# Earlier fill of the second key buffer's constant rows and faster sending of stacked queries in the cross-attention pipeline

A Trainium2 kernel in raw Bass, reviewed for correctness before it was run.

## The reference

~~~python
import numpy as np
import jax
import jax.numpy as jnp
def _softmax(x, axis=-1):
    return jax.nn.softmax(x, axis=axis)
def _gelu(x):
    return jax.nn.gelu(x, approximate=True)
def _silu(x):
    return jax.nn.silu(x)
def _sigmoid(x):
    return jax.nn.sigmoid(x)
def _layernorm(x, axis=-1, eps=1e-05):
    m = jnp.mean(x, axis=axis, keepdims=True)
    v = jnp.var(x, axis=axis, keepdims=True)
    return (x - m) / jnp.sqrt(v + eps)
def _scatter_add(tgt, idx, src, axis=0):
    return tgt.at[idx].add(src)
def _segment_sum(src, seg, n):
    return jax.ops.segment_sum(src, seg, n)
kernel_name = 'mk_perceiver_d1_seqx_r4_9be328'
def setup_inputs(seed: int=0):
    np.random.seed(seed)
    _w = jnp.asarray
    def _rec_inputs():
        import jax
        import jax.numpy as jnp
        _rk = jax.random.key(seed)
        x = 7.22e-05 + 1 * jax.random.normal(jax.random.fold_in(_rk, 1), (16, 64, 256), jnp.float32)
        _lenS = 64 - jax.random.randint(jax.random.fold_in(_rk, 7), (16,), 0, max(1, 64 // 4) + 1, jnp.int32)
        _lenS2 = 1601 - jax.random.randint(jax.random.fold_in(_rk, 8), (16,), 0, max(1, 1601 // 4) + 1, jnp.int32)
        _ctx_1024P = jax.random.normal(jax.random.fold_in(_rk, 11), (16, 16, 256), jnp.float32)
        _ctx_1024c = jax.random.dirichlet(jax.random.fold_in(_rk, 511), 0.3 * jnp.ones((16,), jnp.float32), (16, 1601))
        _ctx_1024t = jnp.einsum('bsk,bkd->bsd', _ctx_1024c, _ctx_1024P)
        _ctx_1024t = _ctx_1024t * jax.lax.rsqrt(jnp.mean(jnp.square(_ctx_1024t)) + 1e-12) * 0.953939
        ctx_1024 = 4.13588e-05 + 0.999923 * (_ctx_1024t + 0.3 * jax.random.normal(jax.random.fold_in(_rk, 611), (16, 1601, 256), jnp.float32))
        return (x, ctx_1024)
    x, ctx_1024 = _rec_inputs()
    def _L0_xattn_setup():
        import jax, jax.numpy as jnp
        import numpy as np
        D_MODEL = 256
        H = 16
        D_K = D_MODEL // H
        key = jax.random.key(seed)
        ks = jax.random.split(key, 11)
        B, S = (4, 512)
        scale = 1.0 / np.sqrt(D_MODEL)
        return {'Q': jax.random.normal(ks[0], (B, S, D_MODEL), jnp.float32), 'K': jax.random.normal(ks[1], (B, S, D_MODEL), jnp.float32), 'V': jax.random.normal(ks[2], (B, S, D_MODEL), jnp.float32), 'Wq': jax.random.normal(ks[3], (D_MODEL, D_MODEL), jnp.float32) * scale, 'bq': jnp.zeros((D_MODEL,), jnp.float32), 'Wk': jax.random.normal(ks[4], (D_MODEL, D_MODEL), jnp.float32) * scale, 'bk': jnp.zeros((D_MODEL,), jnp.float32), 'Wv': jax.random.normal(ks[5], (D_MODEL, D_MODEL), jnp.float32) * scale, 'bv': jnp.zeros((D_MODEL,), jnp.float32), 'Wo': jax.random.normal(ks[6], (D_MODEL, D_MODEL), jnp.float32) * scale, 'bo': jnp.zeros((D_MODEL,), jnp.float32)}
    _L0_xattn_all = _L0_xattn_setup()
    _L0_xattn_in = {k: v for k, v in _L0_xattn_all.items() if k in ('Wq', 'bq', 'Wk', 'bk', 'Wv', 'bv', 'Wo', 'bo')}
    del _L0_xattn_all
    def _L0_attn_setup():
        import jax, jax.numpy as jnp
        import numpy as np
        import math
        DIM = 256
        N_HEADS = 16
        HEAD_DIM = DIM // N_HEADS
        def get_sin_cos(seq_len, dim):
            theta = 10000.0 ** (-jnp.arange(0, dim, 2, dtype=jnp.float32) / dim)
            position = jnp.arange(seq_len, dtype=jnp.float32)
            freqs = position[:, None] * theta[None, :]
            emb = jnp.concatenate([jnp.sin(freqs), jnp.cos(freqs)], axis=-1)
            sin = emb[None, None]
            cos = emb[None, None]
            return (sin, cos)
        def rotate_half(x):
            x1, x2 = (x[..., ::2], x[..., 1::2])
            return jnp.concatenate([-x2, x1], axis=-1)
        def apply_rope(q, k):
            sin, cos = get_sin_cos(q.shape[2], q.shape[-1])
            q = q * cos + rotate_half(q) * sin
            k = k * cos + rotate_half(k) * sin
            return (q, k)
        key = jax.random.key(seed)
        ks = jax.random.split(key, 3)
        B, L, D = (2, 512, DIM)
        x = jax.random.normal(ks[0], (B, L, D), dtype=jnp.float32)
        Wqkv = jax.random.normal(ks[1], (D, 3 * D), dtype=jnp.float32) * (1.0 / math.sqrt(D))
        bqkv = jnp.zeros((3 * D,), dtype=jnp.float32)
        Wout = jax.random.normal(ks[2], (D, D), dtype=jnp.float32) * (1.0 / math.sqrt(D))
        bout = jnp.zeros((D,), dtype=jnp.float32)
        return {'x': x, 'Wqkv': Wqkv, 'bqkv': bqkv, 'Wout': Wout, 'bout': bout}
    _L0_attn_all = _L0_attn_setup()
    _L0_attn_in = {k: v for k, v in _L0_attn_all.items() if k in ('Wqkv', 'bqkv', 'Wout', 'bout')}
    del _L0_attn_all
    def _L0_ffn_setup():
        import jax, jax.numpy as jnp
        import numpy as np
        H = 256
        E = 8
        B, S = (4, 512)
        key = jax.random.key(seed)
        k1, k2, k3, k4 = jax.random.split(key, 4)
        x = jax.random.normal(k1, (B, S, H), dtype=jnp.float32)
        wg = jax.random.normal(k2, (H, E), dtype=jnp.float32) * 0.02
        W = jax.random.normal(k3, (E, H, H), dtype=jnp.float32) * 0.02
        b = jax.random.normal(k4, (E, H), dtype=jnp.float32) * 0.02
        return {'x': x, 'wg': wg, 'W': W, 'b': b}
    _L0_ffn_all = _L0_ffn_setup()
    _L0_ffn_in = {k: v for k, v in _L0_ffn_all.items() if k in ('wg', 'W', 'b')}
    del _L0_ffn_all
    return {'x': x, 'ctx_1024': ctx_1024, 'L0_xattn_Wq': _L0_xattn_in['Wq'], 'L0_xattn_bq': _L0_xattn_in['bq'], 'L0_xattn_Wk': _L0_xattn_in['Wk'], 'L0_xattn_bk': _L0_xattn_in['bk'], 'L0_xattn_Wv': _L0_xattn_in['Wv'], 'L0_xattn_bv': _L0_xattn_in['bv'], 'L0_xattn_Wo': _L0_xattn_in['Wo'], 'L0_xattn_bo': _L0_xattn_in['bo'], 'L0_attn_Wqkv': _L0_attn_in['Wqkv'], 'L0_attn_bqkv': _L0_attn_in['bqkv'], 'L0_attn_Wout': _L0_attn_in['Wout'], 'L0_attn_bout': _L0_attn_in['bout'], 'L0_ffn_wg': _L0_ffn_in['wg'], 'L0_ffn_W': _L0_ffn_in['W'], 'L0_ffn_b': _L0_ffn_in['b']}
def reference(x, ctx_1024, L0_xattn_Wq, L0_xattn_bq, L0_xattn_Wk, L0_xattn_bk, L0_xattn_Wv, L0_xattn_bv, L0_xattn_Wo, L0_xattn_bo, L0_attn_Wqkv, L0_attn_bqkv, L0_attn_Wout, L0_attn_bout, L0_ffn_wg, L0_ffn_W, L0_ffn_b):
    import jax
    import jax.numpy as jnp
    def _L0_xattn_ref(Q, K, V, Wq, bq, Wk, bk, Wv, bv, Wo, bo):
        import jax, jax.numpy as jnp
        import numpy as np
        D_MODEL = 256
        H = 16
        D_K = D_MODEL // H
        B, S, _ = Q.shape
        def proj(x, W, b):
            return (x @ W.T + b).reshape(B, -1, H, D_K).transpose(0, 2, 1, 3)
        q = proj(Q, Wq, bq)
        k = proj(K, Wk, bk)
        v = proj(V, Wv, bv)
        scores = jnp.einsum('bhqd,bhkd->bhqk', q, k) / jnp.sqrt(jnp.float32(D_K))
        attn = jax.nn.softmax(scores, axis=-1)
        ctx = jnp.einsum('bhqk,bhkd->bhqd', attn, v)
        ctx = ctx.transpose(0, 2, 1, 3).reshape(B, S, H * D_K)
        return ctx @ Wo.T + bo
    def _L0_attn_ref(x, Wqkv, bqkv, Wout, bout):
        import jax, jax.numpy as jnp
        import numpy as np
        import math
        DIM = 256
        N_HEADS = 16
        HEAD_DIM = DIM // N_HEADS
        def get_sin_cos(seq_len, dim):
            theta = 10000.0 ** (-jnp.arange(0, dim, 2, dtype=jnp.float32) / dim)
            position = jnp.arange(seq_len, dtype=jnp.float32)
            freqs = position[:, None] * theta[None, :]
            emb = jnp.concatenate([jnp.sin(freqs), jnp.cos(freqs)], axis=-1)
            sin = emb[None, None]
            cos = emb[None, None]
            return (sin, cos)
        def rotate_half(x):
            x1, x2 = (x[..., ::2], x[..., 1::2])
            return jnp.concatenate([-x2, x1], axis=-1)
        def apply_rope(q, k):
            sin, cos = get_sin_cos(q.shape[2], q.shape[-1])
            q = q * cos + rotate_half(q) * sin
            k = k * cos + rotate_half(k) * sin
            return (q, k)
        B, L, D = x.shape
        H, Hd = (N_HEADS, HEAD_DIM)
        qkv = (x @ Wqkv + bqkv).reshape(B, L, 3, H, Hd)
        q, k, v = (qkv[:, :, 0], qkv[:, :, 1], qkv[:, :, 2])
        q = q.transpose(0, 2, 1, 3)
        k = k.transpose(0, 2, 1, 3)
        v = v.transpose(0, 2, 1, 3)
        q, k = apply_rope(q, k)
        scores = jnp.einsum('bhqd,bhkd->bhqk', q, k) / math.sqrt(Hd)
        probs = jax.nn.softmax(scores, axis=-1)
        out = jnp.einsum('bhqk,bhkd->bhqd', probs, v)
        out = out.transpose(0, 2, 1, 3).reshape(B, L, D)
        return out @ Wout + bout
    def _L0_ffn_ref(x, wg, W, b):
        import jax, jax.numpy as jnp
        import numpy as np
        H = 256
        E = 8
        B, S = (4, 512)
        Bb, Ss, Hh = x.shape
        Ee = wg.shape[1]
        T = Bb * Ss
        C = T // Ee
        xt = x.reshape(T, Hh)
        logits = xt @ wg
        probs = jax.nn.softmax(logits, axis=-1)
        idx = jnp.argmax(probs, axis=-1)
        mask = jax.nn.one_hot(idx, Ee, dtype=xt.dtype)
        locations = jnp.cumsum(mask, axis=0) - mask
        mask = mask * (locations < C).astype(xt.dtype)
        gate = jnp.sum(probs * mask, axis=-1)
        loc_s = jnp.sum(locations * mask, axis=-1).astype(jnp.int32)
        loc_oh = jax.nn.one_hot(loc_s, C, dtype=xt.dtype)
        dispatch = mask[:, :, None] * loc_oh[:, None, :]
        combine = gate[:, None, None] * dispatch
        exp_in = jnp.einsum('tec,th->ech', dispatch, xt)
        exp_out = jnp.einsum('ech,efh->ecf', exp_in, W) + b[:, None, :]
        out = jnp.einsum('tec,ecf->tf', combine, exp_out)
        return out.reshape(Bb, Ss, Hh)
    x = x + _L0_xattn_ref(_layernorm(x, axis=-1), ctx_1024, ctx_1024, L0_xattn_Wq, L0_xattn_bq, L0_xattn_Wk, L0_xattn_bk, L0_xattn_Wv, L0_xattn_bv, L0_xattn_Wo, L0_xattn_bo)
    x = x + _L0_attn_ref(_layernorm(x, axis=-1), L0_attn_Wqkv, L0_attn_bqkv, L0_attn_Wout, L0_attn_bout)
    x = x + _L0_ffn_ref(_layernorm(x, axis=-1), L0_ffn_wg, L0_ffn_W, L0_ffn_b)
    return x
_drawn_inputs = setup_inputs
def setup_inputs(seed=0):
    import zlib
    import numpy as np
    out = dict(_drawn_inputs(seed))
    spreads = {'L0_xattn_bq': (0.0, 0.332),
     'L0_xattn_bk': (0.0, 0.8),
     'L0_xattn_bv': (0.0, 0.1),
     'L0_xattn_bo': (0.0, 0.1),
     'L0_attn_bqkv': (0.0, 0.1),
     'L0_attn_bout': (0.0, 0.1)}
    factors = {'L0_ffn_b': 8.0}
    for name, (base, spread) in spreads.items():
        noise = np.random.default_rng([zlib.crc32(name.encode()), seed]).standard_normal(out[name].shape)
        drawn = base * np.exp(spread * noise) if base else spread * noise
        out[name] = jnp.asarray(drawn.astype(out[name].dtype))
    for name, factor in factors.items():
        out[name] = (out[name] * factor).astype(out[name].dtype)
    return out
~~~

## The kernel before

This version passed the check below.

Parts that the change does not touch are left out, as marked.

~~~python
import numpy as np
import concourse.bass as bass
from concourse import mybir
from contextlib import ExitStack
P = 128
D = 256
KT = D // P
HEADS = 16
DH = D // HEADS
B = 16
SQ = 64
SK = 1601
NCH = -(-SK // P)
SKP = SK + SK % 2
LAST = SK - (NCH - 1) * P
HP = HEADS // 2
TILES = B * SQ // P
E = 8
CAP = B * SQ // E
EPS = 1e-5
VW = 66
OW = 65
NPAR = 4
NSB = 2
QSENT = 16 * 3 * 4
QFIRST = 16 * 3 * 4
HALF = TILES // 2
LANES = 2
ROUNDS = TILES // LANES
C_ID, C_TRI, C_MASK, C_J, C_DESC, C_ROPE = 0, 128, 256, 264, 266, 274
NCONST = C_ROPE + 2 * DH
NPIECE = -(-SK // 512)
KUNITS = KT * NPIECE
VUNITS = -(-NCH // 2)
NKV = KUNITS + VUNITS
FULL = SK // 512
MUNITS = 2 * (4 * FULL + 1)
NM = MUNITS + 2
KV_SLOTS = [[0, 1], [2, 3], [8, 9], [4, 5], [6], [10, 7], [], [11], [12], [13], [], [], [14]]
M_COUNT = [0, 0, 0, 3, 1, 2, 2, 4, 4, 3, 2, 2, 3]
M_SLOTS = [list(range(sum(M_COUNT[:k]), sum(M_COUNT[:k + 1]))) for k in range(NCH)]
PE_ORDER, PE_FIRST = '0mKm1mwWKm', 'K0RmmKm1wKWm'
DVE_ORDER, DVE_FIRST = 'mpammKmK', 'KmapmKKmm'
ACT_ORDER, ACT_FIRST = '0K1K', 'KR0K1K'
LOW_AT = [0, 0, 0, 4]
SHIFT_SLOT = 10
SHIFT_POS = [M_SLOTS[SHIFT_SLOT][0], NM - 1]
# ... lines 48 to 57 left out
KV_POS = {u: n for n, u in enumerate(u for slot in KV_SLOTS for u in slot)}
GPS_CHUNKS = [2, 4, 5, 6, 7, 8, 9, 10, 11, 12]
DVE_CHUNKS = [k for k in range(NCH) if k not in GPS_CHUNKS]
LAST_GPS = [0, 3, 6, 9]
LAST_DVE = [k for k in range(NCH) if k not in LAST_GPS]
# ... lines 63 to 77 left out
def low_chunks(step, back):
    last = step.i is None and step.u - back == B - 1
    return (LAST_GPS, LAST_DVE) if last else (GPS_CHUNKS, DVE_CHUNKS)
def wait(eng, sem, step, n, c):
    if step.i is None and n * step.u + c <= 0:
        return
    assert n * step.u + c > 0
# ... lines 85 to 97 left out
S_BANK = [h % NSB for h in range(2 * NCH)]
P_SLOT = [[(k + par) % NPAR for k in range(NCH)] for par in range(2)]
S_PREV = [last_use(h, S_BANK, S_BANK) for h in range(2 * NCH)]
P_PREV = [[last_use(k, P_SLOT[par], P_SLOT[1 - par]) for k in range(NCH)] for par in range(2)]
def build(nc, x, ctxT, wqT, wkT, wvT, bqk, woT, wqkv, wout, brows, wg, weT, be, consts, ones2, out):
    f32, bf16 = mybir.dt.float32, mybir.dt.bfloat16
    ALU, ACT, AX = mybir.AluOpType, mybir.ActivationFunctionType, mybir.AxisListType
    ctx = ExitStack()
    with ctx:
        def sb(name, shape, dt=f32):
            return ctx.enter_context(nc.sbuf_tensor(name, shape, dt))
        def sem(name):
            return ctx.enter_context(nc.semaphore(name))
# ... lines 111 to 122 left out
        klow = sb("klow", [P, KT, SKP], bf16)
        kstack = [sb(f"kstack{p}", [P, HP, SKP], bf16) for p in range(2)]
        vstack = [sb(f"vstack{p}", [P, NCH, HP, VW], bf16) for p in range(2)]
        qstack = [sb(f"qstack{p}", [P, HP, P], bf16) for p in range(2)]
# ... lines 127 to 143 left out
        qT = [prob[2], prob[3]]
        qbd_hi = kstack[1][:, 0:4, :].rearrange("p a n -> p (a n)")[:, 0:B * 2 * P]\
            .rearrange("p (b t c) -> p b t c", b=B, t=KT)
        qbd_lo = kstack[1][:, 4:8, :].rearrange("p a n -> p (a n)")[:, 0:B * 2 * P]\
            .rearrange("p (b t c) -> p b t c", b=B, t=KT)
        q_dram = nc.dram_tensor("q_stacked", [B, 96, HP, P], bf16, kind="Internal").ap()
# ... lines 150 to 162 left out
        we_low = [flat3(clow[k])[:, 0:E * D] for k in range(KT)]
        rooms = [flat3(kstack[p]).bitcast(f32) for p in range(2)]
        rooms += [vstack[p][:, :, :, :].rearrange("p c h n -> p (c h n)").bitcast(f32) for p in range(2)]
        rooms += [prob[p][:, :] for p in range(NPAR)] + [flat3(a).bitcast(f32) for a in (khigh, klow)]
# ... lines 167 to 194 left out
        ps_kv = ctx.enter_context(nc.psum_tensor("ps_kv", [P, 2, 512], f32))
        ps_front = ctx.enter_context(nc.psum_tensor("ps_front", [P, 2, 512], f32))
        ps_score = ctx.enter_context(nc.psum_tensor("ps_score", [P, NSB, 512], f32))
        ps_out = ctx.enter_context(nc.psum_tensor("ps_out", [P, 2, 512], f32))
        f_bank = [[pair[:, n, :] for n in range(2)] for pair in (ps_kv, ps_front)]
        b_bank = [[pair[:, n, :] for n in range(2)] for pair in (ps_score, ps_out)]
        ld_ones, qT_rdy, qbd_hi_rdy = (sem(n) for n in ("ld_ones", "qT_rdy", "qbd_hi_rdy"))
        ld_x, ld_x2, ld_c, ld_w, ld_wq, ld_b, ld_t, ld_e = (
            sem(n) for n in ("ld_x", "ld_x2", "ld_c", "ld_w", "ld_wq", "ld_b", "ld_t", "ld_e"))
        ones_set, chain0, var0_rdy, rs0_rdy = (sem(n) for n in ("ones_set", "chain0", "var0_rdy", "rs0_rdy"))
        fills_set = sem("fills_set")
        h0_rdy, h0T_ps, h0T_rdy, q_ps, qbd_lo_rdy, q_sent, w_rdy = (
            sem(n) for n in ("h0_rdy", "h0T_ps", "h0T_rdy", "q_ps", "qbd_lo_rdy", "q_sent", "w_rdy"))
        c_loaded = [sem("c_loaded0"), sem("c_loaded1")]
        q_loaded = sem("q_loaded")
        k_stacked = [sem(f"k_stacked{hp}") for hp in range(HP)]
        clow_done = sem("clow_done")
        kv_done, kv_free, high_done = sem("kv_done"), sem("kv_free"), sem("high_done")
        m_done, m_free = sem("m_done"), sem("m_free")
        max_done, shift_ready, shift_done, shift_copied = (
            sem(n) for n in ("max_done", "shift_ready", "shift_done", "shift_copied"))
        score_done, exp_done, pv_done = sem("score_done"), sem("exp_done"), sem("pv_done")
        plow_dve, plow_gps = sem("plow_dve"), sem("plow_gps")
        out_copied, out_summed, att_done = sem("out_copied"), sem("out_summed"), sem("att_done")
        ev = {n: sem("t_" + n) for n in (
            "att_b", "attT_ps", "attT", "o_ps", "xb", "x1", "stats1", "agg1", "var1", "rs1", "res",
            "h1", "h1T_ps", "h1T", "h1H", "h1L", "qk_ps", "qk", "v_ps", "v", "rotA", "rotB", "rot",
            "rT_ps", "rT", "kbd", "s_ps0", "s_ps1", "smax0", "smax1", "sub0", "sub1", "exp",
            "ssum", "srec", "pT_ps0", "pT_ps1", "pT", "pv_ps", "att2", "att2T_ps", "att2T",
            "w_ps", "x2", "stats2", "agg2", "var2", "rs2", "h2", "h2T_ps", "h2T", "h2H", "h2L",
            "lg_ps", "lg", "lmax", "lneg", "ranked", "first", "mask", "ex", "gate", "loc_ps",
            "keep", "before", "wgt", "wT_ps", "wT", "b_ps", "y0", "y", "out")}
        e_ps = [sem(f"t_e_ps{n}") for n in range(E // 2)]
        wqkv_rdy, we_rdy = sem("t_wqkv_rdy"), sem("t_we_rdy")
        vbd_zero = sem("t_vbd_zero")
        y_step = [sem(f"t_y_step{n}") for n in lanes]
        locations = lambda n: b_bank[n][1][:, 0:E]
        weights_T = lambda n: b_bank[n][1][0:E, P:2 * P]
        biases = lambda n: b_bank[n][1][:, D:2 * D]
        def added(p, n):
            return p * E + n
        def values(eng, p, back=0):
            due = [p * LANES + (n + 1 - back * LANES) for n in lanes]
            return due if isinstance(p, int) else [eng.snap(value) for value in due]
        def rounds(eng, emit):
            emit(0, values(eng, 0), None)
            for p in range(1, ROUNDS):
                emit(p, values(eng, p), values(eng, p, 1))
            emit(ROUNDS, None, values(eng, ROUNDS, 1))
        block = ctx.enter_context(nc.Block())
        def high(a):
            return a.bitcast(bf16)[:, 1::2]
        def kv_bank(step, u):
            return ps_kv[:, (KV_POS[u] + NKV * step.par) % 2, :]
        def c_high(par, k, n0, n):
            return cbuf[par][:, k, :].bitcast(bf16)[:, 2 * n0 + 1:2 * (n0 + n):2]
        def p_high(slot, c0, n):
            return prob[slot][:, :].bitcast(bf16)[:, 2 * c0 + 1:2 * (c0 + n):2]
        @block.sync
        def _(sp):
            sp.dma_start(x_all[:, 0:HALF * D].rearrange("p (t d) -> p t d", t=HALF),
                         x.rearrange("(t p) d -> p t d", p=P)[:, 0:HALF, :]).then_inc(ld_x, 16)
            sp.dma_start(wq_sb, wqT.rearrange("(k p) n -> p k n", p=P)).then_inc(ld_wq, 16)
            sp.dma_start(cbuf[0][:, :, :], ctxT[0].rearrange("(k p) n -> p k n", p=P)).then_inc(c_loaded[0], 16)
            def steps(step):
                par = step.par
                nxt = step.at(1, 2)
                wait(sp, score_done, step, 2 * NCH, -2 * NCH)
                if step.u == 1:
                    sp.wait_ge(q_sent, QSENT)
                    sp.dma_start(kstack[1][96:98, :, :].rearrange("p a n -> p (a n)").bitcast(f32), ones2)\
                        .then_inc(ld_ones, 16)
                if step.u:
                    sp.dma_start(qstack[par][0:96, :, :], q_dram[step.u]).then_inc(q_loaded, 16)
                for t in range(KT):
                    wait(sp, kv_free, step, NKV, KV_POS[NPIECE * (t + 1) - 1] + 1)
                    for r in range(4):
                        for g, src in enumerate((khigh, klow, khigh)):
                            sp.dma_start(kstack[par][32 * g:32 * g + 32, 4 * t + r, 0:SK],
                                         src[32 * r:32 * r + 32, t, 0:SK]).then_inc(k_stacked[4 * t + r], 16)
                if step.i is not None or step.u + 2 < B:
                    wait(sp, kv_done, step, NKV, NKV)
                    src = ctxT[nxt] if step.i is None else ctxT[bass.ds(nxt, 1)][0]
                    sp.dma_start(cbuf[par][:, :, :], src.rearrange("(k p) n -> p k n", p=P))\
                        .then_inc(c_loaded[par], 16)
            sp.dma_start(kstack[0][96:98, :, :].rearrange("p a n -> p (a n)").bitcast(f32), ones2).then_inc(ld_ones, 16)
            sp.wait_ge(q_ps, 4)
            sp.dma_start(cbuf[1][:, :, :], ctxT[1].rearrange("(k p) n -> p k n", p=P)).then_inc(c_loaded[1], 16)
            for g, parts in enumerate((qbd_hi, qbd_hi, qbd_lo)):
                sp.wait_ge(qbd_lo_rdy if g == 2 else qbd_hi_rdy, KT)
                for r in range(4):
                    sp.dma_start(qstack[0][32 * g:32 * g + 32, 2 * r:2 * r + 2, :], parts[32 * r:32 * r + 32, 0, :, :])\
                        .then_inc(q_loaded, 16)
            run_steps(steps, B)
            sp.wait_ge(kv_done, NKV * B)
            for k in range(KT):
                sp.dma_start(we_sb[k].rearrange("p (e n) -> p e n", e=E),
                             weT.rearrange("e (k p) n -> k p e n", p=P)[k]).then_inc(ev["out"] if k else ld_e, 16)
            for p in range(ROUNDS):
                due = values(sp, p)
                for n in lanes:
                    row = p * (LANES * P) + n * P
                    sp.wait_ge(ev["y"], due[n])
                    sp.wait_ge(ld_x, 16)
                    sp.wait_ge(ld_x2, 16)
                    sp.dma_start(out[row:row + P, :], b_y[n]).then_inc(ev["out"], 16)
            sp.wait_ge(ev["out"], 16 * TILES + 16)
        @block.gpsimd
        def _(pool):
            nc.gpsimd.memset(ones_f[:, :], 1.0).then_inc(ones_set, 1)
            nc.gpsimd.memset(half_neg[:, :], -0.5).then_inc(ones_set, 1)
            pool.wait_ge(ones_set, 2)
            for half in range(2):
                cols = slice(HALF * half, HALF * half + HALF)
                pool.wait_ge(var0_rdy, half + 1)
                nc.gpsimd.tensor_tensor(rs0[:, cols], ve0[:, cols], half_neg[:, cols], ALU.pow).then_inc(rs0_rdy, 1)
            pool.wait_ge(h0_rdy, TILES)
            def low_context(par, quarter):
                k, (a, n) = quarter // 2, ((0, 801), (801, 800))[quarter % 2]
                nc.gpsimd.tensor_tensor(clow[par][:, k, a:a + n], cbuf[par][:, k, a:a + n], c_high(par, k, a, n),
                                        ALU.subtract).then_inc(clow_done, 1)
            pool.wait_ge(c_loaded[0], 16)
            for quarter in range(4):
                low_context(0, quarter)
            pool.dma_start(wo_sb[:, :, :], woT.rearrange("(k p) n -> p k n", p=P)).then_inc(ld_t, 16)
            pool.dma_start(wqkv_sb[:, :, :], wqkv.rearrange("(k p) n -> p k n", p=P)).then_inc(ld_t, 16)
            pool.dma_start(wout_sb[:, :, :], wout.rearrange("(k p) n -> p k n", p=P)).then_inc(ld_t, 16)
            pool.dma_start(wg_sb[:, :, :], wg.rearrange("(k p) n -> p k n", p=P)).then_inc(ld_t, 16)
            pool.dma_start(be_sb[:, :], be).then_inc(ld_t, 16)
            pool.dma_start(brow[:, :, :].rearrange("p a n -> p (a n)"), brows.partition_broadcast(P)).then_inc(ld_t, 16)
            pool.wait_ge(ld_t, 16 * 6)
            for k in range(KT):
                nc.gpsimd.tensor_tensor(wqkv_low[:, k, :], wqkv_sb[:, k, :], high(wqkv_sb[:, k, :]), ALU.subtract)\
                    .then_inc(wqkv_rdy, 1)
            def steps(step):
                par = step.par
                if step.i is not None or step.u + 1 < B:
                    pool.wait_ge(c_loaded[1 - par], ctx_value(step))
                    wait(pool, kv_done, step, NKV, 0)
                    for quarter in range(4):
                        if LOW_AT[quarter] == 0 or not step.attend:
                            low_context(1 - par, quarter)
                if step.attend:
                    b = 1 - par
                    for nth, k in enumerate(low_chunks(step, 1)[0]):
                        if step.i is not None or step.u + 1 < B:
                            for quarter in range(4):
                                if nth and LOW_AT[quarter] == nth:
                                    low_context(1 - par, quarter)
                        _, n = keys_of(k)
# ... lines 345 to 396 left out
        def _(pe):
# ... lines 398 to 438 left out
            def max_scores(step, m):
# ... lines 440 to 444 left out
                for at, hp, n in max_unit(m):
# ... lines 446 to 448 left out
                    mm = nc.tensor.matmul(ps[:, at:at + nn], qstack[par][0:96, q_at(hp), :],
                                          kstack[par][0:96, hp, n0:n0 + nn], start=True, stop=True)
                mm.then_inc(m_done, 1)
            def bank_free(step, pos, back=0):
                pos, back = (pos - 2, back) if pos >= 2 else (pos - 2 + NM, back + 1)
                if pos in SHIFT_POS:
                    wait(pe, shift_copied, step, 2, SHIFT_POS.index(pos) + 1 - 2 * back)
                else:
                    wait(pe, m_free, step, MUNITS, pos - (pos > SHIFT_POS[0]) + 1 - MUNITS * back)
            def shift_rows(step, half, back):
                wait(pe, shift_ready, step, 2, half + 1 - 2 * back)
                bank_free(step, SHIFT_POS[half], back)
                for j in range(4):
                    mm = nc.tensor.matmul(ps_front[96:98, SHIFT_POS[half] % 2, j * P:(j + 1) * P],
                                          mparts[:, 4 * half + j, :], ident_bf[:, :], start=True, stop=True,
                                          tile_position=(0, 96))
                mm.then_inc(shift_done, 1)
            def score_half(step, h):
                k, e = divmod(h, 2)
                n0, nn = keys_of(k)
                par = 1 - step.par
                wait(pe, exp_done, step, 2 * NCH, S_PREV[h] + 1 - 2 * NCH)
                if k == 0:
                    wait(pe, shift_copied, step, 2, e - 1)
                for j in range(4):
                    hp = 4 * e + j
                    mm = nc.tensor.matmul(ps_score[0:nn, S_BANK[h], j * P:(j + 1) * P],
                                          kstack[par][0:98, hp, n0:n0 + nn], qstack[par][0:98, q_at(hp), :],
                                          start=True, stop=True)
                mm.then_inc(score_done, 1)
            def weigh(step, k, back, half):
                b = (step.par + back) % 2
                n0, nn = keys_of(k)
                slot = P_SLOT[b][k]
                if half == 0:
                    gps, dve = low_chunks(step, back)
                    if k in gps:
                        wait(pe, plow_gps, step, len(GPS_CHUNKS), gps.index(k) + 1 - back * len(GPS_CHUNKS))
                    else:
                        wait(pe, plow_dve, step, len(DVE_CHUNKS), dve.index(k) + 1 - back * len(DVE_CHUNKS))
                    if k == 0:
                        wait(pe, out_copied, step, 1, -back)
                for hp in range(4 * half, 4 * half + 4):
                    o = ps_out[:, half, (hp % 4) * OW:(hp % 4 + 1) * OW]
                    for part in range(2):
                        lhs = plow[slot][0:nn, hp * P:(hp + 1) * P] if part else p_high(slot, hp * P, P)[0:nn]
                        mm = nc.tensor.matmul(o, lhs, vstack[b][0:nn, k, hp, 0:OW],
                                              start=(k == 0 and part == 0 and hp % 4 == 0),
                                              stop=(k == NCH - 1 and part == 1 and hp % 4 == 3),
                                              skip_group_check=True)
                if half == 1:
                    mm.then_inc(pv_done, 1)
            def steps(step):
                def weigh_part(k, half):
                    if k >= 2 and step.attend:
                        weigh(step, k - 2, 1, half)
                    if k < 2 and step.tail:
                        weigh(step, NCH - 2 + k, 2, half)
                for k in range(NCH):
                    ms = list(M_SLOTS[k]) if step.front else []
                    kv = list(KV_SLOTS[k]) if step.front else []
                    if k == 0 and step.front:
                        pe.wait_ge(c_loaded[step.par], step.half(1) * 16)
                        wait(pe, clow_done, step, 4, 4)
                    if k == 0 and step.i is None and step.u == 1:
                        pe.wait_ge(fills_set, 2)
                        pe.wait_ge(ld_ones, 32)
                    if k == SHIFT_SLOT and step.front:
                        shift_rows(step, 0, 0)
                    for what in PE_FIRST if k == 0 else PE_ORDER:
                        if what == "m" and ms:
                            max_scores(step, ms.pop(0))
                        if what == "K" and kv:
                            project(step, kv.pop(0))
                        if what == "R" and step.attend:
                            shift_rows(step, 1, 1)
                        if what in "01" and step.attend:
                            score_half(step, 2 * k + int(what))
                        if what in "wW":
                            weigh_part(k, "wW".index(what))
            run_steps(steps, B + 2)
            def transposes(dst, src, need, done, value):
                pe.wait_ge(ev[need], value)
                for j in range(src.shape[1] // P):
                    mm = nc.tensor.transpose(dst[:, j * P:(j + 1) * P], src[:, j * P:(j + 1) * P], ident)
                mm.then_inc(ev[done], 1)
            def product(dst, lhsT, rhs, done):
                for k in range(KT):
                    mm = nc.tensor.matmul(dst, lhsT[:, k, :], rhs(k), start=(k == 0), stop=(k == KT - 1))
                mm.then_inc(done, 1)
            def product3(dst, rows_high, rows_low, w, w_low, done, low_event, value):
                for k in range(KT):
                    for part, rhs in enumerate((high(w(k)), w_low(k))):
                        nc.tensor.matmul(dst, rows_high[:, k, :], rhs, start=(k == 0 and part == 0), stop=False)
                pe.wait_ge(ev[low_event], value)
                for k in range(KT):
                    mm = nc.tensor.matmul(dst, rows_low[:, k, :], high(w(k)), start=False, stop=(k == KT - 1))
                mm.then_inc(done, 1)
            def experts(n, pair, value):
                if pair == 0:
                    pe.wait_ge(ev["h2H"], value)
                cols = slice(2 * pair * D, 2 * (pair + 1) * D)
                product3(b_bank[n][pair % 2], b_high[n], b_low[n], lambda k: we_sb[k][:, cols],
                         lambda k: we_low[k][:, cols], e_ps[pair], "h2L", value)
            pe.wait_ge(ld_t, 16 * 6)
            pe.wait_ge(ld_e, 16)
            pe.wait_ge(ev["out"], 16)
            pe.wait_ge(wqkv_rdy, KT)
            pe.wait_ge(ones_set, 2)
            def emit(p, front, back):
                for n in lanes if back else ():
                    pe.wait_ge(y_step[n], added(p, -2))
                    transposes(b_bank[n][0], b_rows[n], "att2", "att2T_ps", back[n])
                for n in lanes if front else ():
                    transposes(f_bank[n][0], f_rows[n], "att_b", "attT_ps", front[n])
                for n in lanes if back else ():
                    pe.wait_ge(ev["att2T"], back[n])
                    pe.wait_ge(y_step[n], added(p, 0))
                    product(b_bank[n][1][:, 0:D], b_T[n], lambda k: wout_sb[:, k, :], ev["w_ps"])
                for n in lanes if front else ():
                    pe.wait_ge(ev["attT"], front[n])
                    product(f_bank[n][1][:, 0:D], f_T[n], lambda k: wo_sb[:, k, :], ev["o_ps"])
                for n in lanes if back else ():
                    transposes(b_bank[n][0], b_rows[n], "h2", "h2T_ps", back[n])
                for n in lanes if front else ():
                    transposes(f_bank[n][0], f_rows[n], "h1", "h1T_ps", front[n])
                for n in lanes if back else ():
                    pe.wait_ge(ev["h2T"], back[n])
                    product(b_bank[n][1][:, 0:E], b_T[n], lambda k: wg_sb[:, k, :], ev["lg_ps"])
                for n in lanes if front else ():
                    pe.wait_ge(ev["h1H"], front[n])
                    for dst, cols, done in ((f_bank[n][0], slice(0, 2 * D), "qk_ps"),
                                            (f_bank[n][1][:, 0:D], slice(2 * D, 3 * D), "v_ps")):
# ... lines 582 to 632 left out
        def _(act):
# ... lines 634 to 639 left out
            for t in range(TILES):
                act.wait_ge(h0T_ps, t + 1)
                for k, hT in enumerate(h0T):
                    cp = nc.scalar.copy(hT[:, t * P:(t + 1) * P], ps_front[:, t % 2, k * P:(k + 1) * P])
                cp.then_inc(h0T_rdy, 1)
            act.wait_ge(ld_w, 32)
            for n in range(2):
                nc.scalar.copy(w_hi[n][:, :, :], w_f[n][:, :, :]).then_inc(w_rdy, 1)
            for half in range(2):
                for o in range(KT):
                    act.wait_ge(qT_rdy, KT * half + o + 1)
                    for j in range(2):
                        cp = nc.scalar.activation(
                            qbd_hi[:, half * HALF * 2:(half + 1) * HALF * 2, o, j * SQ:(j + 1) * SQ],
                            qT[o][:, half * 512:half * 512 + 512].rearrange("p (b q) -> p b q", q=SQ), ACT.Copy,
                            scale=jmask[:, j:j + 1])
                    cp.then_inc(qbd_hi_rdy, 1)
            def send_q(n):
                g, r = divmod(n, 4)
                parts = qbd_lo if g == 2 else qbd_hi
                act.wait_ge(qbd_lo_rdy if g == 2 else qbd_hi_rdy, 2 * KT)
                act.dma_start(q_dram[:, 32 * g:32 * g + 32, 2 * r:2 * r + 2, :].rearrange("b q t c -> q b (t c)"),
                              parts[32 * r:32 * r + 32, :, :, :].rearrange("q b t c -> q b (t c)")).then_inc(q_sent, 16)
            def high_part(step, u):
                par = step.par
                wait(act, kv_done, step, NKV, KV_POS[u] + 1)
                if u < KUNITS:
                    t, n = divmod(u, NPIECE)
                    n0, nn = piece(n)
                    if n == 0:
                        for r in range(4):
                            wait(act, k_stacked[4 * t + r], step, 48, 0)
                    nc.scalar.activation(khigh[:, t, n0:n0 + nn], kv_bank(step, u)[:, 0:nn], ACT.Identity,
                                         bias=bcol[:, 1, t:t + 1]).then_inc(high_done, 1)
                else:
                    c0 = 2 * (u - KUNITS)
                    nch = min(2, NCH - c0)
                    rows = P if c0 + nch < NCH else LAST
                    if u == KUNITS:
                        wait(act, pv_done, step, NCH, -NCH)
                    nc.scalar.copy(vstack[par][0:rows, c0:c0 + nch, :, 0:32],
                                   kv_bank(step, u)[0:rows, 0:nch * D].rearrange("p (c h d) -> p c h d", c=nch, h=HP))\
                        .then_inc(high_done, 1)
            def exponentials(step, h):
                k, e = divmod(h, 2)
                b = 1 - step.par
                _, nn = keys_of(k)
                slot = P_SLOT[b][k]
                wait(act, score_done, step, 2 * NCH, h + 1 - 2 * NCH)
                if e == 0:
                    wait(act, pv_done, step, NCH, P_PREV[b][k] + 1 - NCH)
                nc.scalar.activation(prob[slot][0:nn, e * 512:e * 512 + 512], ps_score[0:nn, S_BANK[h], :], ACT.Exp)\
                    .then_inc(exp_done, 1)
            def copy_shift(step, half, back):
                wait(act, shift_done, step, 2, half + 1 - 2 * back)
                nc.scalar.copy(qstack[(step.par + back) % 2][96:98, half::2, :],
                               ps_front[96:98, SHIFT_POS[half] % 2, :].rearrange("p (h c) -> p h c", h=4))\
                    .then_inc(shift_copied, 1)
            def steps(step):
                for k in range(NCH):
                    kv = list(KV_SLOTS[k]) if step.front else []
                    if k == SHIFT_SLOT and step.front:
                        copy_shift(step, 0, 0)
                    if k == 2 and step.tail:
                        wait(act, pv_done, step, NCH, -NCH)
                        nc.scalar.copy(osb2[:, :, :], ps_out[:, :, 0:4 * OW]).then_inc(out_copied, 1)
                    if step.u == 0 and k:
                        send_q(k - 1)
                    for what in ACT_FIRST if k == 0 else ACT_ORDER:
                        if what == "K" and kv:
                            high_part(step, kv.pop(0))
                        if what == "R" and step.attend:
                            copy_shift(step, 1, 1)
                        if what in "01" and step.attend:
                            exponentials(step, 2 * k + int(what))
            run_steps(steps, B + 2)
            def evacuate(dst, src, need, done, value):
                act.wait_ge(ev[need], value)
                nc.scalar.copy(dst, src).then_inc(ev[done], 1)
            def transposed(rows, src, name, due, high_rows=None):
                for n in lanes:
                    evacuate(flat3(rows[n]), src[n][:, 0:D], name + "T_ps", name + "T", due[n])
                    if high_rows:
                        nc.scalar.copy(flat3(high_rows[n]), src[n][:, 0:D]).then_inc(ev[name + "H"], 1)
            def emit(p, front, back):
                if back:
                    transposed(b_T, [a[0] for a in b_bank], "att2", back)
                if front:
                    transposed(f_T, [a[0] for a in f_bank], "att", front)
                if back:
                    transposed(b_T, [a[0] for a in b_bank], "h2", back, b_high)
                if front:
                    transposed(f_T, [a[0] for a in f_bank], "h1", front, f_high)
                for n in lanes if back else ():
                    act.wait_ge(ev["lneg"], back[n])
                    nc.scalar.activation(ex[n][:, :], lg[n][:, :], ACT.Exp, bias=lneg[n][:, :],
                                         accum_out=lsum[n][:, :])\
                        .then_inc(ev["ex"], 1)
                for n in lanes if front else ():
                    evacuate(flat3(qkT[n]), f_bank[n][0], "rT_ps", "rT", front[n])
                for n in lanes if back else ():
                    evacuate(wT[n][:, :], weights_T(n), "wT_ps", "wT", back[n])
                for n in lanes if front else ():
                    for g in range(2):
                        act.wait_ge(ev[f"sub{g}"], front[n])
                        e = nc.scalar.activation(sc[n][:, g, :], sc[n][:, g, :], ACT.Exp)
                    e.then_inc(ev["exp"], 1)
                for n in lanes if front else ():
                    for g in range(2):
                        act.wait_ge(ev[f"pT_ps{g}"], front[n])
                        cp = nc.scalar.copy(flat3(pT[n])[:, g * 512:(g + 1) * 512], f_bank[n][g])
                    cp.then_inc(ev["pT"], 1)
            rounds(act, emit)
        @block.vector
        def _(dve):
            count = [0]
            def link(ins):
                count[0] += 1
                ins.then_inc(chain0, 1)
                dve.wait_ge(chain0, count[0])
            for p in range(2):
                nc.vector.memset(vstack[p][:, :, :, 64:66], 1.0).then_inc(fills_set, 1)
            dve.wait_ge(ld_b, 16)
            nc.vector.tensor_scalar_mul(bq4[:, :], bcol[:, 0, :], DH ** -0.5)
            dve.wait_ge(ld_c, 16)
            nc.vector.tensor_copy(ident_bf[:, :], ident)
            for half, loaded in enumerate((ld_x, ld_x2)):
                tiles = range(HALF * half, HALF * half + HALF)
                dve.wait_ge(loaded, 16)
                for t in tiles:
                    st = nc.vector.bn_stats(st0[:, t, :], x_all[:, t * D:(t + 1) * D])
                link(st)
                for t in tiles:
                    ag = nc.vector.bn_aggr(mv0[:, t, :], st0[:, t, :])
# ... lines 774 to 865 left out
            def steps(step):
                for k in range(NCH):
                    ms = list(M_SLOTS[k]) if step.front else []
                    kv = list(KV_SLOTS[k]) if step.front else []
                    for what in DVE_FIRST if k == 0 else DVE_ORDER:
                        if what == "m" and ms:
                            maximum(step, ms.pop(0))
                        if what == "K" and kv:
                            low_part(step, kv.pop(0))
                        if what == "p" and step.attend and k >= 1 and k - 1 in low_chunks(step, 1)[1]:
                            low_prob(step, k - 1)
                        if what == "a" and k == 3 and step.tail:
                            attended(step)
                if step.attend and NCH - 1 in low_chunks(step, 1)[1]:
                    low_prob(step, NCH - 1)
            run_steps(steps, B + 2)
# ... lines 882 to 941 left out
            def emit(p, front, back):
# ... lines 943 to 945 left out
                for n in lanes:
                    if front:
                        tt(f_x[n], f_bank[n][1][:, 0:D], f_x[n], ALU.add, "x1", front[n], ("xb", "o_ps"))
                        moments(n, "1", f_x[n], front[n])
                    if back and n == 0:
                        for m in lanes:
                            normalised(m, "2", b_x[m], b_rows[m], back[m])
# ... lines 953 to 1031 left out
_INS = ["x", "ctxT", "wqT", "wkT", "wvT", "bqk", "woT", "wqkv", "wout", "brows", "wg", "weT", "be", "consts", "ones2"]
# ... lines 1033 to 1046 left out
def kernel(**inputs):
# ... lines 1048 to 1053 left out
    arrays = {
# ... lines 1055 to 1060 left out
        "wg": a["L0_ffn_wg"], "weT": t(a["L0_ffn_W"], 0, 2, 1), "be": a["L0_ffn_b"], "consts": shape_constants(),
        "ones2": np.full((2, HP * SKP // 2), ONES2, np.float32),
        "bqk": t(_np.stack([a["L0_xattn_bq"], a["L0_xattn_bk"]]).reshape(2, KT, P), 2, 0, 1),
        "brows": _np.concatenate([a["L0_xattn_bv"], a["L0_xattn_bo"], a["L0_attn_bqkv"], a["L0_attn_bout"]]),
# ... lines 1065 to 1067 left out
    for name in _INS:
        v = _np.ascontiguousarray(arrays[name])
        ins[f"in_{name}"] = v
        args.append(nc.dram_tensor(f"in_{name}", v.shape, _mybir.dt.from_np(v.dtype), kind="ExternalInput").ap())
    args.append(nc.dram_tensor("out_0", (B * SQ, D), _mybir.dt.float32, kind="ExternalOutput").ap())
# ... lines 1073 to 1076 left out
~~~

## The change

The two constant rows at partitions 96 to 98 of `kstack[1]` are loaded during step 0, once the stacked queries that occupied the buffer have gone to DRAM, so that step 1 no longer opens with that transfer. ScalarE issues its twelve `send_q` transfers two per slot in slots 1 to 6, so that `q_sent` fills earlier. TensorE's wait is split to match: the first attending step needs only the rows of `kstack[0]`, and the rows of `kstack[1]` are required from step 2.

~~~diff
--- before.py
+++ after.py
@@ -259,20 +259,20 @@
             def steps(step):
                 par = step.par
                 nxt = step.at(1, 2)
                 wait(sp, score_done, step, 2 * NCH, -2 * NCH)
-                if step.u == 1:
-                    sp.wait_ge(q_sent, QSENT)
-                    sp.dma_start(kstack[1][96:98, :, :].rearrange("p a n -> p (a n)").bitcast(f32), ones2)\
-                        .then_inc(ld_ones, 16)
                 if step.u:
                     sp.dma_start(qstack[par][0:96, :, :], q_dram[step.u]).then_inc(q_loaded, 16)
                 for t in range(KT):
                     wait(sp, kv_free, step, NKV, KV_POS[NPIECE * (t + 1) - 1] + 1)
                     for r in range(4):
                         for g, src in enumerate((khigh, klow, khigh)):
                             sp.dma_start(kstack[par][32 * g:32 * g + 32, 4 * t + r, 0:SK],
                                          src[32 * r:32 * r + 32, t, 0:SK]).then_inc(k_stacked[4 * t + r], 16)
+                if step.u == 0:
+                    sp.wait_ge(q_sent, QSENT)
+                    sp.dma_start(kstack[1][96:98, :, :].rearrange("p a n -> p (a n)").bitcast(f32), ones2)\
+                        .then_inc(ld_ones, 16)
                 if step.i is not None or step.u + 2 < B:
                     wait(sp, kv_done, step, NKV, NKV)
                     src = ctxT[nxt] if step.i is None else ctxT[bass.ds(nxt, 1)][0]
                     sp.dma_start(cbuf[par][:, :, :], src.rearrange("(k p) n -> p k n", p=P))\
@@ -511,8 +511,10 @@
                         pe.wait_ge(c_loaded[step.par], step.half(1) * 16)
                         wait(pe, clow_done, step, 4, 4)
                     if k == 0 and step.i is None and step.u == 1:
                         pe.wait_ge(fills_set, 2)
+                        pe.wait_ge(ld_ones, 16)
+                    if k == 0 and step.u == 2:
                         pe.wait_ge(ld_ones, 32)
                     if k == SHIFT_SLOT and step.front:
                         shift_rows(step, 0, 0)
                     for what in PE_FIRST if k == 0 else PE_ORDER:
@@ -702,10 +704,11 @@
                         copy_shift(step, 0, 0)
                     if k == 2 and step.tail:
                         wait(act, pv_done, step, NCH, -NCH)
                         nc.scalar.copy(osb2[:, :, :], ps_out[:, :, 0:4 * OW]).then_inc(out_copied, 1)
-                    if step.u == 0 and k:
-                        send_q(k - 1)
+                    if step.u == 0 and 1 <= k <= 6:
+                        send_q(2 * k - 2)
+                        send_q(2 * k - 1)
                     for what in ACT_FIRST if k == 0 else ACT_ORDER:
                         if what == "K" and kv:
                             high_part(step, kv.pop(0))
                         if what == "R" and step.attend:
~~~

## The check

The check is the build for the chip, then a run in the instruction-level simulator with its race detector on. The run must end, and the outputs must be finite and agree with the reference within bounds. The ways it can end:

A. it passes
B. a data race: two accesses to the same memory (SBUF, PSUM or DRAM) that nothing orders, a PSUM bank conflict among them
C. a semaphore race: a wait that different increments can meet, or an increment or clear that is not ordered with a wait and can change what the wait sees
D. deadlock or hang: instructions wait on each other for ever, whether the build finds the cycle, the simulator stops, or the run times out
E. NaN or inf turns up in an output or on the way
F. wrong values: finite, but they differ from the reference by more than the check allows
G. a read of memory that was never written or still holds another tile's data, or an access out of bounds
H. the build refuses the kernel: no space, an operand or instruction that the hardware rules do not allow, or a check of the builder such as low-precision accumulation
I. the chip stops the program with an error

## The review, before the run

**`send_q` coverage.** The guard `1 <= k <= 6` with `2 * k - 2` and `2 * k - 1` issues 0 to 11 once each. That gives 12 × 16 = 192 = `QSENT`, and the wait takes the full total. Safe.

**Query reads from `q_dram`.** The `q_sent` wait now sits in SP's step 0, before every read of `q_dram[step.u]` (from step 1) on the same engine. Safe.

**Overwriting the staged queries.** `qbd_hi` and `qbd_lo` live in `kstack[1]`, and the new DMA overwrites partitions 96 and 97.
- The `send_q` reads are covered by `q_sent`.
- The batch-0 `qstack[0]` loads with r = 3 also read those partitions, and SP no longer passes its `kv_done` wait first.
- SP has passed `kv_free` at `KV_POS[7] + 1` = 11 for t = 1. Position 10 belongs to slot 5, while TensorE's first `max_scores`, which reads `qstack[0]`, is in slot 3.
- If that unit waits for `q_loaded` as its operands require (the lines are not shown), the reads have finished. ScalarE's last sends follow slot 5's `high_part` calls, which gives the same chain.

**Deadlock.** SP now holds the load of context 2 behind `q_sent`.
- ScalarE reaches slot 6 after projection positions 0 to 10. Those need only the `kstack[0]` copies already issued and prologue results.
- `qbd_lo_rdy` at 2·KT does not appear in the shown VectorE `steps`, so it belongs to the prologue.
- No path leads back to the held load.

**Which rows each step needs.** `score_half` reads `kstack[1 - step.par][0:98]`: buffer 0 at step 1, buffer 1 at step 2. `max_scores` reads only rows 0:96. The intended split is right, and a wait for 32 repeated inside a loop is harmless.

**`ld_ones` (least trust).** Two DMAs increment this semaphore by 16 each. SP issues the `kstack[0]` fill before `run_steps` and the `kstack[1]` fill in step 0.
- The old TensorE wait took all 32, which only both completions can meet.
- The new wait at step 1 is `pe.wait_ge(ld_ones, 16)`, meant to prove that the `kstack[0]` fill landed.
- SP never waits on `ld_ones` between the two DMAs. None of its other waits (`q_ps`, `qbd_hi_rdy`, `qbd_lo_rdy`, `kv_free`, `q_sent`) counts the first fill's increment. TensorE's first shown wait on it comes in step 1, while the second DMA is issued in step 0.
- As far as the waits on `ld_ones` show, 16 can be the second DMA alone or parts of each.

Issue order on one queue does not repair this. The Trainium skill's page "DMA: Bandwidth & Descriptors" says that completion is not FIFO per issuing engine. It also says that an HWDGE DMA (issued from SP or ACT) on k engines has 16 − k of its increments written at once. By the page's rule, these two-partition fills use few engines if the outer dimension of 2 governs. At k = 2 the two issues alone would add 28, past the threshold.

Elsewhere the code avoids this. `c_loaded` has one semaphore per buffer. `ld_t` is awaited at 16·6. Each later `c_loaded[0]` load follows `kv_done`, hence follows the earlier wait. The new wait has no such chain, so the race detector should object to it even if simulated timing gives right values. Separate semaphores per fill, or an SP wait for `ld_ones` at 16 before the second fill, would close it.

**Numerics and layout.** The data, shapes and dtypes of the moved transfers are unchanged.

Chances: A 15%, B 7%, C 72%, D 2%, E 1%, F 1%, G 1%, H 1%, I 0%.

Forecast: C

## The result

The version failed with a semaphore race.

~~~text
SemaphoreRace: PE (I-1540) waits for semaphore $100 ld_ones >= 16, which can be met by SP (I-55) (incremented it to 16) and also by SP (I-100) (incremented it to 32): on hardware the wait may pass after either.
~~~

## The repair

A later version passed the same check. Against the failing version:

~~~diff
--- before.py
+++ after.py
@@ -192,19 +192,19 @@
         lmax, lneg, lsum, first, gate, spare = (lane_tiles(n, [P, 1]) for n in
                                                 ("lmax", "lneg", "lsum", "first", "gate", "spare"))
         wT = lane_tiles("wT", [E, P])
         ps_kv = ctx.enter_context(nc.psum_tensor("ps_kv", [P, 2, 512], f32))
         ps_front = ctx.enter_context(nc.psum_tensor("ps_front", [P, 2, 512], f32))
         ps_score = ctx.enter_context(nc.psum_tensor("ps_score", [P, NSB, 512], f32))
         ps_out = ctx.enter_context(nc.psum_tensor("ps_out", [P, 2, 512], f32))
         f_bank = [[pair[:, n, :] for n in range(2)] for pair in (ps_kv, ps_front)]
         b_bank = [[pair[:, n, :] for n in range(2)] for pair in (ps_score, ps_out)]
-        ld_ones, qT_rdy, qbd_hi_rdy = (sem(n) for n in ("ld_ones", "qT_rdy", "qbd_hi_rdy"))
+        ld_ones, ld_ones2, qT_rdy, qbd_hi_rdy = (sem(n) for n in ("ld_ones", "ld_ones2", "qT_rdy", "qbd_hi_rdy"))
         ld_x, ld_x2, ld_c, ld_w, ld_wq, ld_b, ld_t, ld_e = (
             sem(n) for n in ("ld_x", "ld_x2", "ld_c", "ld_w", "ld_wq", "ld_b", "ld_t", "ld_e"))
         ones_set, chain0, var0_rdy, rs0_rdy = (sem(n) for n in ("ones_set", "chain0", "var0_rdy", "rs0_rdy"))
         fills_set = sem("fills_set")
         h0_rdy, h0T_ps, h0T_rdy, q_ps, qbd_lo_rdy, q_sent, w_rdy = (
             sem(n) for n in ("h0_rdy", "h0T_ps", "h0T_rdy", "q_ps", "qbd_lo_rdy", "q_sent", "w_rdy"))
         c_loaded = [sem("c_loaded0"), sem("c_loaded1")]
         q_loaded = sem("q_loaded")
         k_stacked = [sem(f"k_stacked{hp}") for hp in range(HP)]
@@ -232,19 +232,19 @@
         weights_T = lambda n: b_bank[n][1][0:E, P:2 * P]
         biases = lambda n: b_bank[n][1][:, D:2 * D]
         def added(p, n):
             return p * E + n
         def values(eng, p, back=0):
             due = [p * LANES + (n + 1 - back * LANES) for n in lanes]
             return due if isinstance(p, int) else [eng.snap(value) for value in due]
         def rounds(eng, emit):
             emit(0, values(eng, 0), None)
-            for p in range(1, ROUNDS):
+            with eng.Fori(1, ROUNDS) as p:
                 emit(p, values(eng, p), values(eng, p, 1))
             emit(ROUNDS, None, values(eng, ROUNDS, 1))
         block = ctx.enter_context(nc.Block())
         def high(a):
             return a.bitcast(bf16)[:, 1::2]
         def kv_bank(step, u):
             return ps_kv[:, (KV_POS[u] + NKV * step.par) % 2, :]
         def c_high(par, k, n0, n):
             return cbuf[par][:, k, :].bitcast(bf16)[:, 2 * n0 + 1:2 * (n0 + n):2]
@@ -265,45 +265,45 @@
                 for t in range(KT):
                     wait(sp, kv_free, step, NKV, KV_POS[NPIECE * (t + 1) - 1] + 1)
                     for r in range(4):
                         for g, src in enumerate((khigh, klow, khigh)):
                             sp.dma_start(kstack[par][32 * g:32 * g + 32, 4 * t + r, 0:SK],
                                          src[32 * r:32 * r + 32, t, 0:SK]).then_inc(k_stacked[4 * t + r], 16)
                 if step.u == 0:
                     sp.wait_ge(q_sent, QSENT)
                     sp.dma_start(kstack[1][96:98, :, :].rearrange("p a n -> p (a n)").bitcast(f32), ones2)\
-                        .then_inc(ld_ones, 16)
+                        .then_inc(ld_ones2, 16)
                 if step.i is not None or step.u + 2 < B:
                     wait(sp, kv_done, step, NKV, NKV)
                     src = ctxT[nxt] if step.i is None else ctxT[bass.ds(nxt, 1)][0]
                     sp.dma_start(cbuf[par][:, :, :], src.rearrange("(k p) n -> p k n", p=P))\
                         .then_inc(c_loaded[par], 16)
             sp.dma_start(kstack[0][96:98, :, :].rearrange("p a n -> p (a n)").bitcast(f32), ones2).then_inc(ld_ones, 16)
             sp.wait_ge(q_ps, 4)
             sp.dma_start(cbuf[1][:, :, :], ctxT[1].rearrange("(k p) n -> p k n", p=P)).then_inc(c_loaded[1], 16)
             for g, parts in enumerate((qbd_hi, qbd_hi, qbd_lo)):
                 sp.wait_ge(qbd_lo_rdy if g == 2 else qbd_hi_rdy, KT)
                 for r in range(4):
                     sp.dma_start(qstack[0][32 * g:32 * g + 32, 2 * r:2 * r + 2, :], parts[32 * r:32 * r + 32, 0, :, :])\
                         .then_inc(q_loaded, 16)
             run_steps(steps, B)
             sp.wait_ge(kv_done, NKV * B)
             for k in range(KT):
                 sp.dma_start(we_sb[k].rearrange("p (e n) -> p e n", e=E),
                              weT.rearrange("e (k p) n -> k p e n", p=P)[k]).then_inc(ev["out"] if k else ld_e, 16)
-            for p in range(ROUNDS):
+            with sp.Fori(0, ROUNDS) as p:
                 due = values(sp, p)
                 for n in lanes:
-                    row = p * (LANES * P) + n * P
+                    row = sp.snap(p * (LANES * P) + n * P)
                     sp.wait_ge(ev["y"], due[n])
                     sp.wait_ge(ld_x, 16)
                     sp.wait_ge(ld_x2, 16)
-                    sp.dma_start(out[row:row + P, :], b_y[n]).then_inc(ev["out"], 16)
+                    sp.dma_start(out[bass.ds(row, P), :], b_y[n]).then_inc(ev["out"], 16)
             sp.wait_ge(ev["out"], 16 * TILES + 16)
         @block.gpsimd
         def _(pool):
             nc.gpsimd.memset(ones_f[:, :], 1.0).then_inc(ones_set, 1)
             nc.gpsimd.memset(half_neg[:, :], -0.5).then_inc(ones_set, 1)
             pool.wait_ge(ones_set, 2)
             for half in range(2):
                 cols = slice(HALF * half, HALF * half + HALF)
                 pool.wait_ge(var0_rdy, half + 1)
@@ -508,19 +508,19 @@
                     ms = list(M_SLOTS[k]) if step.front else []
                     kv = list(KV_SLOTS[k]) if step.front else []
                     if k == 0 and step.front:
                         pe.wait_ge(c_loaded[step.par], step.half(1) * 16)
                         wait(pe, clow_done, step, 4, 4)
                     if k == 0 and step.i is None and step.u == 1:
                         pe.wait_ge(fills_set, 2)
                         pe.wait_ge(ld_ones, 16)
                     if k == 0 and step.u == 2:
-                        pe.wait_ge(ld_ones, 32)
+                        pe.wait_ge(ld_ones2, 16)
                     if k == SHIFT_SLOT and step.front:
                         shift_rows(step, 0, 0)
                     for what in PE_FIRST if k == 0 else PE_ORDER:
                         if what == "m" and ms:
                             max_scores(step, ms.pop(0))
                         if what == "K" and kv:
                             project(step, kv.pop(0))
                         if what == "R" and step.attend:
                             shift_rows(step, 1, 1)
~~~

## Which parts matter

Each of these was run through the same check:

- the repair without its part at lines 241 to 241 (from `for p in range(1, ROUNDS):`) of the failing version: passed the check
- the repair without its part at lines 293 to 296 (from `for p in range(ROUNDS):`) of the failing version: passed the check
- the repair without its part at lines 517 to 517 (from `pe.wait_ge(ld_ones, 32)`) of the failing version: deadlocked ("DeadlockException: Deadlock detected! / simulate(): machine quiescent with 5 timeline(s) still parked — deadlock: /   core 0 I-11210: parked on SemWait { wait: SyncWait { sync_type: semaphore, id: 136, ant_name: Some("kv_done"), wait_mode: sem_ge_imm, wait_value: Some(31), wait_reg: None }, receive_overhead_ns: 4 }")
- only the part of the repair at lines 201 to 201 (from `ld_ones, qT_rdy, qbd_hi_rdy = (sem(n) for n in ("ld_ones", "qT_rdy", "`) of the failing version: failed with a semaphore race, as before
- only the part of the repair at lines 241 to 241 (from `for p in range(1, ROUNDS):`) of the failing version: failed with a semaphore race, as before
- only the part of the repair at lines 300 to 300 (from `sp.dma_start(out[row:row + P, :], b_y[n]).then_inc(ev["out"], 16)`) of the failing version: failed with a semaphore race, as before

## Why

**The fault.** Two fills count on one semaphore, and the change adds a wait for half of the total.

- Before `run_steps`, SP issues the fill of `kstack[0][96:98, :, :]` with `.then_inc(ld_ones, 16)`.
- In its step 0, the changed SP issues the fill of `kstack[1][96:98, :, :]`, again with `.then_inc(ld_ones, 16)`.
- At step 1, TensorE now executes `pe.wait_ge(ld_ones, 16)`, meant to show that the `kstack[0]` rows have landed.

In the printed code nothing between the two fills waits for the first to complete. SP waits on `q_ps`, `qbd_hi_rdy`, `qbd_lo_rdy`, `kv_free` and `q_sent`, and none of these counts the first fill's increment. TensorE's first printed wait on `ld_ones` is the new one, and SP does not hold the second fill back for it. So, as far as the waits on `ld_ones` show, either can supply the count when TensorE tests for 16.

The message says this: I-55 "incremented it to 16", I-100 "incremented it to 32", and "on hardware the wait may pass after either". The code has two increments in that order, so I-55 fits the `kstack[0]` fill and I-100 the `kstack[1]` fill.

The earlier version waited for 32 at step 1. That is the sum of both increments, so the order of completion did not matter.

**The repair.** Three edits act together: the declaration of `ld_ones2`, `.then_inc(ld_ones2, 16)` on the `kstack[1]` fill, and `pe.wait_ge(ld_ones2, 16)` at step 2. Each semaphore then has one DMA, and each wait takes that DMA's whole increment. This is a cure: a wait can no longer pass on the other fill.

The runs agree.

- The declaration alone failed as before, since no instruction uses the new name.
- Without the edit of the step 2 wait, the kernel deadlocked. In TensorE's code, `pe.wait_ge(ld_ones, 32)` for step 2 stands before that step's `project` calls, and `ld_ones` now only reaches 16. The parked `kv_done` wait for 31 fits step 2's first projection: `NKV` is 8 + 7 = 15, and 15 · 2 + 0 + 1 = 31, the form of ScalarE's wait in `high_part`. So the parked wait is probably ScalarE's, for a projection that TensorE has not reached; the message does not name the engine. The increment of `kv_done` is on left-out lines, so this link is inferred, and only one of the five parked timelines is printed.

**No part in it.** The `Fori` loops in `rounds` and in SP's output loop, with `sp.snap` and `bass.ds`, do not bear on the race. The repair passed without the edit at line 241 and also without the one at lines 293 to 296. Lines 241 and 300, each applied alone, failed as before.

**Not settled.** The three `ld_ones2` edits with neither loop edit: not run. The repair without the new `.then_inc(ld_ones2, 16)`: not run; by the code, `ld_ones2` would then never be incremented, and both fills would again count on `ld_ones` at the step 1 wait. Waiting for `ld_ones` at 32 in step 1 again, with the earlier fill kept: not run.

## On a chip

Possibly: as far as the new wait alone orders things, TensorE could read `kstack[0][96:98]` in `score_half` before the constants have landed and produce wrong scores. This rests on the Trainium skill's page "DMA: Bandwidth & Descriptors", which says completion is not FIFO per issuing engine and that two DMAs in flight on one semaphore can meet a wait early. The first fill is issued well before the wait, waits on left-out lines may also cover it, and no run shows whether a chip would actually hit the window.

## The review in hindsight

The review was right in both letter and place. The deciding step was to look for anything that holds the second fill until the first has completed: "SP never waits on `ld_ones` between the two DMAs." It then went through SP's other waits and concluded that "16 can be the second DMA alone or parts of each", which agrees with the tool's report that either fill's increment can meet the wait. Comparing with `c_loaded` and `ld_t`, where waits are ordered or take the total, showed that the new wait was the exception.

One claim is untested. It says that separate semaphores "or an SP wait for `ld_ones` at 16 before the second fill" would close it, as if the two were equal. Only separate semaphores were run. The SP wait would order the two fills, but unlike the `c_loaded` chain it would not order the second fill after TensorE's wait, and whether the checker accepts that is not run.

## What to carry to other kernels

When a wait for the total of several DMAs is split into a wait for part of it, check that every other increment of that semaphore is ordered after the counted ones or after the partial wait. Issue order on one engine does not make a partial count name a particular DMA. Where no wait orders such transfers, give each separately awaited one its own semaphore, and change its increment and all its waits together: here the moved increment with the old wait for 32 deadlocked.
